# A change to a kernel

A Trainium2 kernel in Tile for eight cores. Each change is traced through the code before it is run; then its result is given, and at the end why.

## The inputs

From the reference program:

~~~python
kernel_name = 'mk_seq_postln_d2_jaxref_r8_2ad373'
~~~

The reference program's inputs, by name, type and shape, before any split over the cores:

~~~text
L0_attn_x: bfloat16 [1, 1024, 256]
L0_attn_Wq: bfloat16 [16, 256, 16]
L0_attn_bq: bfloat16 [16, 16]
L0_attn_Wk: bfloat16 [16, 256, 16]
L0_attn_bk: bfloat16 [16, 16]
L0_attn_Wv: bfloat16 [16, 256, 16]
L0_attn_bv: bfloat16 [16, 16]
L0_attn_Wo: bfloat16 [256, 256]
L0_attn_bo: bfloat16 [256]
L0_ffn_w_router: bfloat16 [8, 256]
L0_ffn_wg: bfloat16 [8, 128, 256]
L0_ffn_wu: bfloat16 [8, 128, 256]
L0_ffn_wd: bfloat16 [8, 256, 128]
L0_ffn_sw_gate: bfloat16 [512, 256]
L0_ffn_sw_up: bfloat16 [512, 256]
L0_ffn_sw_down: bfloat16 [256, 512]
L0_ffn_gate_w: bfloat16 [1, 256]
L1_attn_wq: bfloat16 [256, 256]
L1_attn_wk: bfloat16 [256, 256]
L1_attn_wv: bfloat16 [256, 256]
L1_attn_wo: bfloat16 [256, 256]
L1_ffn_Wg: bfloat16 [256, 4]
L1_ffn_bg: bfloat16 [4]
L1_ffn_W1: bfloat16 [4, 256, 1024]
L1_ffn_W2: bfloat16 [4, 1024, 256]
~~~

## The kernel

This version passes the check below. Parts that the changes do not touch are left out, as marked.

~~~python
import numpy as np
import concourse.bass as bass
from concourse import mybir
F32 = mybir.dt.float32
F16 = mybir.dt.float16
BF16 = mybir.dt.bfloat16
I32 = mybir.dt.int32
AF = mybir.ActivationFunctionType
OP = mybir.AluOpType
AX = mybir.AxisListType
CORES = ("core_a", "core_b", "hbm")
GROUPS = [list(range(8))]
# ... lines 13 to 29 left out
def kernel(tc, ins, outs):
    nc = tc.nc
    out = outs[0]
    V, A, G, PE, SP = nc.vector, nc.scalar, nc.gpsimd, nc.tensor, nc.sync
    rope_d = nc.inline_tensor(_rope_tables(), name="rope_tables")
    PSUM = bass.MemoryType.PSUM
    with (
        tc.tile_pool(name="consts", bufs=1) as cp,
        tc.tile_pool(name="work", bufs=1) as wp,
        tc.tile_pool(name="pt", bufs=3) as ptp,
        tc.tile_pool(name="ps_s", bufs=2, space=PSUM) as ps_s,
        tc.tile_pool(name="ps_acc", bufs=1, space=PSUM) as ps_acc,
        tc.tile_pool(name="ps_m", bufs=2, space=PSUM) as ps_m,
        tc.manual_schedule(engines={mybir.EngineType.PE, mybir.EngineType.Activation, mybir.EngineType.DVE, mybir.EngineType.SP}),
    ):
        x_sb = cp.tile([128, 8, 256], BF16, name="x_sb")
        xv = ins["L0_attn_x"][0].rearrange("(t p) c -> p t c", p=128)
        wqk = cp.tile([128, 8, 2, 16], BF16, name="wqk")
        wv0 = cp.tile([128, 2, 2, 16], BF16, name="wv0")
        bvb = cp.tile([128, 32], BF16, name="bvb")
        brow = cp.tile([128, 128], BF16, name="brow")
        SP.dma_start(out=x_sb[:, 0:4, :], in_=xv[:, 0:4, :])
        scratch = cp.tile([128, 512], BF16, name="scratch")
# ... lines 53 to 55 left out
        SP.dma_start(out=wqk[:, 0:4:2].rearrange("p h k d -> p h (k d)"), in_=ins["L0_attn_Wq"].rearrange("h (p k) d -> p h (k d)", p=128))
        SP.dma_start(out=wqk[:, 4:8:2].rearrange("p h k d -> p h (k d)"), in_=ins["L0_attn_Wk"].rearrange("h (p k) d -> p h (k d)", p=128))
        bcols = brow[0:1, :].rearrange("o (j h d) -> o j h d", j=2, h=2)
        SP.dma_start(out=bcols[:, 0, :, 0:16], in_=ins["L0_attn_bq"][:, :].rearrange("(o h) d -> o h d", o=1))
        SP.dma_start(out=bcols[:, 1, :, 0:16], in_=ins["L0_attn_bk"][:, :].rearrange("(o h) d -> o h d", o=1))
        SP.dma_start(out=x_sb[:, 4:8, :], in_=xv[:, 4:8, :])
        SP.dma_start(out=wv0[:].rearrange("p h k d -> p h (k d)"), in_=ins["L0_attn_Wv"].rearrange("h (p k) d -> p h (k d)", p=128))
        SP.dma_start(out=bvb[:], in_=ins["L0_attn_bv"][:, :].rearrange("h d -> (h d)").rearrange("(o f) -> o f", o=1).to_broadcast([128, 32]))
        ones_c = cp.tile([128, 1], BF16, name="ones_c")
        V.memset(ones_c[:], 1.0)
        warm = cp.tile([128, 1], F32, name="warm")
        A.activation(warm[:], scratch[:, 0:1], AF.Exp)
        qbd0 = cp.tile([128, 2, 1024], F16, name="qbd0")
        kT = cp.tile([128, 1024], F16, name="kT")
        V.memset(kT[:], 0.0)
        V.memset(qbd0[:], 0.0)
        idb = cp.tile([128, 128], BF16, name="idb")
        G.memset(idb[:], 1.0)
        G.affine_select(out=idb[:], in_=idb[:], pattern=[[-1, 128]], base=0, channel_multiplier=1, compare_op=OP.is_equal, fill=0.0)
        v0 = wp.tile([128, 8, 2, 17], F16, name="v0")
        G.memset(v0[:], 1.0)
        tri = cp.tile([128, 128], BF16, name="tri")
        G.memset(tri[:], 1.0)
        G.affine_select(out=tri[:], in_=tri[:], pattern=[[1, 128]], base=0, channel_multiplier=-1, compare_op=OP.is_ge, fill=0.0)
        idh = cp.tile([128, 128], F16, name="idh")
        G.tensor_copy(idh[:], idb[:])
        hm = cp.tile([128, 8, 128], F16, name="hm")
        G.memset(hm[:], 1.0)
        G.affine_select(out=hm[:], in_=hm[:], pattern=[[-16, 8], [0, 128]], base=0, channel_multiplier=1, compare_op=OP.is_ge, fill=0.0)
        G.affine_select(out=hm[:], in_=hm[:], pattern=[[16, 8], [0, 128]], base=15, channel_multiplier=-1, compare_op=OP.is_ge, fill=0.0)
        hmask = hm[:, :, 0]
        ones_r = cp.tile([1, 128], BF16, name="ones_r")
        G.memset(ones_r[:], 1.0)
        mhalf = cp.tile([128, 1], F32, name="mhalf")
        G.memset(mhalf[:], -0.5)
        idf = cp.tile([128, 128], F32, name="idf")
        G.tensor_copy(idf[:], idb[:])
        def pe_warm(n, cols, src=None):
            src = scratch if src is None else src
            ps = ps_s.tile([128, 2, 512], F32, tag="s", name="pwarm")
            for _ in range(n):
                PE.matmul(ps[:, 0, 0:cols], lhsT=src[:, 0:128], rhs=src[:, 0:cols], start=True, stop=True)
        pe_warm(5, 512)
        wg_n = cp.tile([128, 8, 256], BF16, name="wg_n")
        wu_n = cp.tile([128, 8, 256], BF16, name="wu_n")
        wd_n = cp.tile([128, 8, 2, 128], BF16, name="wd_n")
        sg_n = cp.tile([128, 4, 256], BF16, name="sg_n")
        su_n = cp.tile([128, 4, 256], BF16, name="su_n")
        sd_n = cp.tile([128, 2, 4, 128], BF16, name="sd_n")
        SP.dma_start(out=sg_n[:], in_=ins["L0_ffn_sw_gate"].rearrange("(b p) h -> p b h", p=128))
        SP.dma_start(out=su_n[:], in_=ins["L0_ffn_sw_up"].rearrange("(b p) h -> p b h", p=128))
        SP.dma_start(out=sd_n[:], in_=ins["L0_ffn_sw_down"].rearrange("(j p) (b i) -> p j b i", p=128, b=4))
        SP.dma_start(out=wg_n[:], in_=ins["L0_ffn_wg"].rearrange("e i h -> i e h"))
        SP.dma_start(out=wu_n[:], in_=ins["L0_ffn_wu"].rearrange("e i h -> i e h"))
        for e in range(0, 8, 4):
            SP.dma_start(out=wd_n[:, e:e + 4].rearrange("p e j i -> p (e j) i"), in_=ins["L0_ffn_wd"][e:e + 4].rearrange("e (j p) i -> p (e j) i", p=128))
        pid = SP.partition_id()
        x_own = cp.tile([128, 256], BF16, name="x_own")
        SP.dma_start(out=x_own[:], in_=ins["L0_attn_x"][0, bass.ds(pid * 128, 128), :])
        rope = cp.tile([128, 2, 128], F32, name="rope")
        SP.dma_start(out=rope[:], in_=rope_d[bass.ds(pid * 128, 128), :].rearrange("p (a t) -> p a t", a=2))
        wo0 = cp.tile([128, 2, 256], BF16, name="wo0")
        SP.dma_start(out=wo0[:], in_=ins["L0_attn_Wo"].rearrange("(k p) n -> p k n", p=128))
        bo = cp.tile([1, 256], BF16, name="bo")
        SP.dma_start(out=bo[:], in_=ins["L0_attn_bo"][:].rearrange("(o f) -> o f", o=1))
        router_n = cp.tile([9, 256], BF16, name="router_n")
        SP.dma_start(out=router_n[0:8, :], in_=ins["L0_ffn_w_router"][:, :])
        SP.dma_start(out=router_n[8:9, :], in_=ins["L0_ffn_gate_w"][:, :])
        l1n = {}
# ... lines 125 to 134 stand in the diff
            ps = ps_m.tile([128, len(blocks), 128], BF16, tag="m", name="tp")
            for i, b in enumerate(blocks):
                PE.transpose(ps[:, i, :], b, idb[:])
            copy(dst, ps[:])
        def vcopy(o, i):
            V.tensor_copy(o, i)
        def acopy(o, i):
            A.copy(o, i)
        def normalize(acc, dst, n):
            r = wp.tile([128, n], F32, name="rden", bufs=2)
            V.reciprocal(r[:], acc[:, :, 16])
            V.tensor_tensor(dst, acc[:, :, 0:16], r[:].unsqueeze(2).to_broadcast([128, n, 16]), op=OP.mult)
        def peaks(nq, nk, n):
            pn = ps_acc.tile([16, 2, 128], F32, tag="acc", name="pn")
            PE.matmul(pn[0:n, 0, :], lhsT=nq, rhs=idb[:], start=True, stop=True)
            PE.matmul(pn[0:n, 1, :], lhsT=nk, rhs=idb[:], start=True, stop=True)
            return pn
        def exceeds(pn, n, name):
            mx = wp.tile([16, 2], F32, name=name + "_mx")
            V.tensor_reduce(mx[0:n], pn[0:n], axis=AX.X, op=OP.max)
            big = wp.tile([16, 1], BF16, name=name + "_big")
            V.tensor_scalar(big[0:n], mx[0:n, 0:1], mx[0:n, 1:2], 16.0 * SAFE_SQ, op0=OP.mult, op1=OP.is_gt)
            pc = ps_acc.tile([1, 1], F32, tag="acc", name="pcnt")
            PE.matmul(pc[:], lhsT=big[0:n], rhs=ones_c[0:n, :], start=True, stop=True)
# ... lines 159 to 166 stand in the diff
                V.tensor_copy(s[:], ps[:])
            else:
                V.tensor_tensor(s[:], ps[:], mask, op=OP.add)
            m = wp.tile([128, 1], F32, name="x_m")
            V.tensor_reduce(m[:], s[:], axis=AX.X, op=OP.max)
            V.tensor_scalar(m[:], m[:], -0.25, None, op0=OP.mult)
            p = wp.tile([128, 8, 128], BF16, name="x_p")
            A.activation(p[:].rearrange("p a b -> p (a b)"), s[:], AF.Exp, bias=m[:], scale=0.25)
            pT = wp.tile([128, 8, 128], BF16, name="x_pT")
            transpose_blocks([p[:, i, :] for i in range(8)], pT[:], vcopy)
            a = ps_m.tile([128, 1, 17], F32, tag="m", name="x_a")
            for i in range(8):
                PE.matmul(a[:, 0, :], lhsT=pT[:, i, :], rhs=values(i), start=i == 0, stop=i == 7)
            normalize(a[:], dst.unsqueeze(1), 1)
        bqk = cp.tile([128, 1], F32, name="bqk")
        wqc = cp.tile([128, 2, 8, 16], BF16, name="wqc")
        xT = wp.tile([128, 2, 1024], BF16, name="xT")
        def x_transposes(half):
            ps = []
            for k in range(2):
                p = ps_s.tile([128, 4, 128], BF16, tag="s", name="xtp") if half == 0 else ps_acc.tile([128, 4, 128], BF16, tag=("acc", "acc2")[k], name="xtp1")
                for t in range(4):
                    PE.transpose(p[:, t, :], x_sb[:, 4 * half + t, k:256:2], idb[:])
                ps.append(p)
            for k in range(2):
                (acopy if k else vcopy)(xT[:, k, 512 * half:512 * half + 512], ps[k][:].rearrange("p t c -> p (t c)"))
        def qk(c0, n):
            pq = ps_m.tile([128, n], F32, tag="m", name="pq")
# ... lines 195 to 197 left out
        def values(half):
            pv = ps_m.tile([128, 4, 2, 16], F32, tag="m", name="pv")
            for t in range(4):
                tok = slice(512 * half + 128 * t, 512 * half + 128 * t + 128)
                for k in range(2):
                    PE.matmul(pv[:, t], lhsT=xT[:, k, tok], rhs=wv0[:, :, k, :], start=k == 0, stop=k == 1)
            V.tensor_tensor(v0[:, 4 * half:4 * half + 4, :, 0:16], pv[:], bvb[:].rearrange("p (h d) -> p h d", h=2).unsqueeze(1).to_broadcast([128, 4, 2, 16]), op=OP.add)
        def put_k(c0, ps):
            V.tensor_scalar(kT[0:64, c0:c0 + ps.shape[1]], ps[64:128, :], bqk[64:128, :], None, op0=OP.add)
        def put_q(h, c0, ps, eng):
            r = slice(32 * h, 32 * h + 32)
            dst, src = qbd0[r, h, c0:c0 + ps.shape[1]], ps[r, :]
            if eng is A:
                A.activation(dst, src, AF.Identity, bias=bqk[r, :])
            else:
                V.tensor_scalar(dst, src, bqk[r, :], None, op0=OP.add)
        segs = [[(0, 0, 4)], [(1, 1, 3), (3, 3, 1)], [(2, 2, 2), (6, 6, 2)], [(5, 5, 3), (7, 7, 1)], [(4, 4, 4)], [(0, 4, 4)], [(1, 4, 4)], [(2, 4, 4)], [(3, 4, 4)]]
        acc0 = [ps_acc.tile([128, 4, 2, 17], F32, tag="acc", name="acc0a"), ps_acc.tile([128, 4, 2, 17], F32, tag="acc2", name="acc0b")]
# ... lines 216 to 218 left out
        def scores0(i):
            sts[i] = st = ps_s.tile([128, 2, 512], F32, tag="s", name="st")
            off = 0
            for kb, qb, n in segs[i]:
                for h in range(2):
                    PE.matmul(st[:, h, off:off + 128 * n], lhsT=kT[:, 128 * kb:128 * kb + 128], rhs=qbd0[:, h, 128 * qb:128 * (qb + n)], start=True, stop=True)
                off += 128 * n
        def exps0(i):
            pts[i] = pt = ptp.tile([128, 2, 4, 128], BF16, tag="pt", name="pt")
            A.activation(pt[:].rearrange("p h s q -> p h (s q)"), sts[i][:], AF.Exp, scale=0.25)
            slot = 0
            for kb, qb, n in segs[i]:
                if kb == qb:
                    V.tensor_tensor(pt[:, :, slot, :], pt[:, :, slot, :], tri[:].unsqueeze(1).to_broadcast([128, 2, 128]), op=OP.mult)
                slot += n
        def apply0(i):
            todo = []
            slot = 0
            for kb, qb, n in segs[i]:
                todo += [(kb == qb + j, slot + j, kb, qb + j) for j in range(n)]
                slot += n
            for _, sl, kb, qb in sorted(todo):
                g = qb // 4
                for h in range(2):
                    left[g] -= 1
                    PE.matmul(
                        acc0[g][:, qb % 4, h, :], lhsT=pts[i][:, h, sl, :], rhs=v0[:, kb, h, :],
                        start=seen[g], stop=left[g] == 0, skip_group_check=True,
# ... lines 247 to 255 left out
        jobs = [
# ... lines 257 to 260 left out
        for k in range(2):
            jobs.append(([wg_n[:, e, k * 128:(k + 1) * 128] for e in range(8)], wgT[:, k]))
        for k in range(2):
            jobs.append(([wu_n[:, e, k * 128:(k + 1) * 128] for e in range(8)], wuT[:, k]))
        for b in range(2):
            jobs.append(([wd_n[:, 4 * b + e, j, :] for e in range(4) for j in range(2)], wdT[:, 4 * b:4 * b + 4].rearrange("p e j i -> p (e j) i")))
        part = {}
        def half_job(i, p):
            blocks, dst = jobs[i]
            if p == 0:
                part[i] = ps_m.tile([128, 8, 128], BF16, tag="m", name="tp")
            for j in range(4 * p, 4 * p + 4):
                PE.transpose(part[i][:, j, :], blocks[j], idb[:])
# ... lines 274 to 279 stand in the diff
        V.tensor_copy(wqc[:].rearrange("p k j d -> p j k d"), wqk[:])
        V.tensor_copy(bqk[:], pb[:])
        pqa, pqb = qk(0, 256), qk(256, 256)
        put_k(0, pqa[:])
        put_q(0, 256, pqb[:], A)
        put_q(0, 0, pqa[:], V)
        put_q(1, 256, pqb[:], A)
        put_q(1, 0, pqa[:], V)
        A.activation(kT[0:64, 256:512], pqb[64:128, :], AF.Identity, bias=bqk[64:128, :])
        x_transposes(1)
        scores0(0)
        pqc = qk(512, 512)
        put_k(512, pqc[:])
        put_q(0, 512, pqc[:], V)
        exps0(0)
# ... lines 295 to 381 stand in the diff
            SP.dma_start(out=w1[:, e], in_=ins["L1_ffn_W1"][e].rearrange("(k p) h -> p k h", p=128))
        for e in range(4):
            SP.dma_start(out=w2[:, e], in_=ins["L1_ffn_W2"][e].rearrange("(b p) d -> p b d", p=128))
        def to_T(src16, name):
            ps = ps_m.tile([128, 2, 128], F16, tag="m", name="xps")
            for k in range(2):
                PE.transpose(ps[:, k, :], src16[:, k * 128:(k + 1) * 128], idh[:])
            t = wp.tile([128, 2, 128], F16, name=name)
            V.tensor_copy(t[:], ps[:])
            return t
        def layer_norm(r, name, full=True):
# ... lines 393 to 398 left out
            V.tensor_scalar(ve[:], mv[:, 1:2], 1e-5, None, op0=OP.add)
            G.tensor_tensor(rstd[:], ve[:], mhalf[:], op=OP.pow)
            hi = wp.tile([128, 256], F16 if full else BF16, name=name + "h")
            V.tensor_scalar(hi[:], r, mv[:, 0:1], rstd[:], op0=OP.subtract, op1=OP.mult)
            if not full:
                return hi
            nmr = wp.tile([128, 1], F32, name="nmr")
            V.tensor_scalar(nmr[:], mv[:, 0:1], rstd[:], -1.0, op0=OP.mult, op1=OP.mult)
            xT = to_T(hi[:], name + "T")
            x32 = wp.tile([128, 256], F32, name=name)
            A.activation(x32[:], r, AF.Identity, bias=nmr[:], scale=rstd[:])
            lo = wp.tile([128, 256], F16, name=name + "l")
            V.tensor_tensor(lo[:], x32[:], hi[:], op=OP.subtract)
            return hi, x32, lo, xT
# ... lines 413 to 425 stand in the diff
            pg = ps_s.tile([128, 2, 4, 128], F32, tag="s", name="pg")
            gT, uT = (sgT, suT) if c == 0 else (wgT[:, :, 4 * c - 4:4 * c], wuT[:, :, 4 * c - 4:4 * c])
            for j, wT in ((0, gT), (1, uT)):
                for e in range(4):
                    for k in range(2):
                        PE.matmul(pg[:, j, e, :], lhsT=wT[:, k, e, :], rhs=x1T[:, k, :], start=k == 0, stop=k == 1)
            pgs.append(pg)
        sils, hus = [], []
        def silu_up(c):
            sil = wp.tile([128, 4, 128], F32, name="sil", bufs=2)
            sils.append(sil)
            A.activation(sil[:], pgs[c][:, 0], AF.Silu)
            hu = wp.tile([128, 4, 128], F32, name="hu", bufs=2)
            hus.append(hu)
            V.tensor_tensor(hu[:], pgs[c][:, 1], sil[:], op=OP.mult)
        pcs, hcs = [], []
        def spread(c):
            pc = ps_m.tile([128, 4, 128], F32, tag="m", name="pc")
            pcs.append(pc)
            for e in range(4 if c else 1):
                col = 4 * c - 4 + e if c else 8
                PE.matmul(pc[:, e, :], lhsT=comb[:, col:col + 1].to_broadcast([128, 128]), rhs=idh[:], start=True, stop=True)
        def combine(c):
            hc = wp.tile([128, 4, 128], F16, name="hc", bufs=2)
            hcs.append(hc)
            V.tensor_tensor(hc[:], hus[c][:], pcs[c][:] if c else pcs[c][:, 0:1, :].to_broadcast([128, 4, 128]), op=OP.mult)
# ... lines 452 to 455 left out
        acc_f = ps_acc.tile([128, 256], F32, tag="acc2", name="acc_f")
        gate_up(0)
        x1lT = to_T(x1l[:], "x1lT")
        lg = ps_m.tile([128, 9], F32, tag="m", name="lg")
        for i, (xt, k) in enumerate(((x1T, 0), (x1T, 1), (x1lT, 0), (x1lT, 1))):
            PE.matmul(lg[:], lhsT=xt[:, k, :], rhs=wrT[:, k, :], start=i == 0, stop=i == 3)
        top = wp.tile([128, 8], F32, name="top")
        V.max(top[:], lg[:, 0:8])
        nm = wp.tile([128, 1], F32, name="nm")
        V.tensor_scalar(nm[:], top[:, 0:1], top[:, 1:2], -0.5, op0=OP.add, op1=OP.mult)
        msk = wp.tile([128, 9], F32, name="msk")
        G.memset(msk[:, 8:9], 0.5)
# ... lines 468 to 497 stand in the diff
            G.memset(t[:], 0.0)
            for k in range(2):
# ... lines 500 to 506 stand in the diff
            for j, w in enumerate((l1T[n][:], l1T[n + "r"])):
                for k in range(2):
                    PE.matmul(pa[:, j, :], lhsT=w[:, k, 128 * g:128 * g + 128], rhs=x2T[:, k, :], start=k == 0, stop=k == 1)
            t1 = wp.tile([128, 2, 128], F32, name="rt1", bufs=2)
            V.tensor_tensor(t1[:], pa[:], rope[:], op=OP.mult)
            V.tensor_tensor(dst, t1[:, 0, :], t1[:, 1, :], op=OP.add)
        kR = wp.tile([128, 2, 128], F16, name="kR")
# ... lines 514 to 521 stand in the diff
        pvv = ps_s.tile([128, 256], F32, tag="s", name="pvv")
# ... lines 523 to 557 stand in the diff
            st = ps_s.tile([128, 8, 128], F32, tag="s", name="st1")
            for q in range(2):
                PE.matmul(
                    st[:, 4 * q:4 * q + 4, :].rearrange("p h q -> p (h q)"), lhsT=k_all[:, g, kb, :],
                    rhs=qbd[:, g, 4 * q:4 * q + 4, :].rearrange("p h q -> p (h q)"), start=True, stop=True,
                )
            pt1[i] = ptp.tile([128, 8, 128], BF16, tag="pt", name="pt1")
            A.activation(pt1[i][:], st[:], AF.Exp, scale=0.25)
        def apply1(i):
            g, kb = divmod(i, 8)
            for h in range(8):
                PE.matmul(
                    acc1[g][:, h, :], lhsT=pt1[i][:, h, :], rhs=v_all[:, g, kb, 17 * h:17 * h + 17],
                    start=kb == 0 and h == 0, stop=kb == 7 and h == 7, skip_group_check=True,
                )
            if kb == 7:
                normalize(acc1[g][:], y1[:, 128 * g:128 * g + 128].rearrange("p (h d) -> p h d", h=8), 8)
        scores1(0)
        scores1(1)
# ... lines 577 to 603 stand in the diff
        def expert_in(e):
            ph = ps_s.tile([128, 8, 128], F32, tag="s", name="ph")
            for b in range(8):
                for k in range(2):
                    PE.matmul(ph[:, b, :], lhsT=w1[:, e, k, 128 * b:128 * b + 128], rhs=x3T[:, k, :], start=k == 0, stop=k == 1)
            h1s[e] = wp.tile([128, 8, 128], F16, name="h1", bufs=2)
            A.activation(h1s[e][:], ph[:], AF.Gelu)
        ys = wp.tile([128, 4, 256], F16, name="ys")
        def expert_out(e):
# ... lines 613 to 653 stand in the diff
        expert_in(2)
        A.copy(ys[:, 0, :], acc_y[0][:, 0, :])
        expert_out(1)
        expert_in(3)
        A.copy(ys[:, 1, :], acc_y[0][:, 1, :])
# ... lines 659 to 687 stand in the diff
        with tc.collective(replica_groups=GROUPS, shared_outs=[fin_all[:]], sems=1) as cc:
            (recv,) = cc.sems
            inc = cc.remote_dma_broadcast_einops(fin_all[:], fin[:], remote_sem=recv, repeat="R p f -> S p R f")
            cc.wait_inc(recv, inc, acquire=[fin_all[:]])
        SP.dma_start(out=out[0].rearrange("(r p) f -> p r f", p=128), in_=fin_all[:])
~~~

## The check

Each version is built for the chip and then run in the instruction-level simulator with its race detector on. The run must end, and the outputs must be finite and agree with the reference within bounds. A version can fail by a data race, a semaphore race, a deadlock, NaN or inf, wrong values, a read of memory that it has not written, or a refusal by the build. The simulator fills memory that was never written with NaN and refuses most reads of bytes that still belong to an earlier tile. Tile gives a tile its slot at its first write; tiles of one tag take their slots in the order in which the code first writes them, while other ready work may be reordered; a deadlock over slots is found when the kernel is built.

## Change 1, to the kernel above

~~~diff
--- before.py
+++ after.py
@@ -125,10 +125,12 @@
         for n in ("wk", "wv", "wq", "wo"):
             l1n[n] = cp.tile([128, 2, 256], BF16, name=n + "_n")
             SP.dma_start(out=l1n[n][:], in_=ins["L1_attn_" + n].rearrange("(b p) c -> p b c", p=128))
-        wgr = cp.tile([128, 2, 4], BF16, name="wgr")
-        SP.dma_start(out=wgr[:], in_=ins["L1_ffn_Wg"].rearrange("(k p) e -> p k e", p=128))
-        bg = cp.tile([1, 4], BF16, name="bg")
-        SP.dma_start(out=bg[:], in_=ins["L1_ffn_bg"][:].rearrange("(o f) -> o f", o=1))
+        wgr = cp.tile([128, 2, 8], BF16, name="wgr")
+        G.memset(wgr[:], 0.0)
+        SP.dma_start(out=wgr[:, :, 0:4], in_=ins["L1_ffn_Wg"].rearrange("(k p) e -> p k e", p=128))
+        bg = cp.tile([1, 8], BF16, name="bg")
+        G.memset(bg[:], -3.0e38)
+        SP.dma_start(out=bg[:, 0:4], in_=ins["L1_ffn_bg"][:].rearrange("(o f) -> o f", o=1))
         w1 = cp.tile([128, 4, 2, 1024], BF16, name="w1")
         w2 = cp.tile([128, 4, 8, 256], BF16, name="w2")
         def transpose_blocks(blocks, dst, copy):
@@ -159,8 +161,7 @@
             fl = wp.tile([1, 1], I32, name=name)
             V.tensor_scalar(fl[:], pc[:], 0.5, None, op0=OP.is_gt)
             return fl
-        def exact_head(scores, values, dst, mask):
-            ps = ps_s.tile([128, 1024], F32, tag="s", name="x_ps")
+        def exact_head(ps, scores, values, dst, mask):
             scores(ps)
             s = wp.tile([128, 1024], F32, name="x_s")
             if mask is None:
@@ -274,6 +275,12 @@
             if p:
                 V.tensor_copy(dst, part[i][:])
         y_mine = wp.tile([128, 8, 32], F16, name="y_mine")
+        sq = wp.tile([128, 3, 1024], BF16, name="sq")
+        srcs = (qbd0[:, 0, :], qbd0[:, 1, :], kT[:])
+        def square(half):
+            for i in range(3):
+                sl = slice(512 * half, 512 * half + 512)
+                G.tensor_tensor(sq[:, i, sl], srcs[i][:, sl], srcs[i][:, sl], op=OP.mult)
         x_transposes(0)
         pb = ps_m.tile([128, 1], F32, tag="m", name="pb")
         PE.matmul(pb[:], lhsT=brow[:], rhs=ones_c[:], start=True, stop=True)
@@ -295,87 +302,84 @@
         put_q(1, 512, pqc[:], A)
         scores0(1)
         exps0(1)
+        square(0)
         values(0)
         scores0(2)
         exps0(2)
+        square(1)
+        half_job(0, 0)
+        half_job(0, 1)
         apply0(0)
         values(1)
         scores0(3)
         exps0(3)
         apply0(1)
-        sq = wp.tile([128, 3, 1024], BF16, name="sq")
-        srcs = (qbd0[:, 0, :], qbd0[:, 1, :], kT[:])
-        def square(i):
-            G.tensor_tensor(sq[:, i, :], srcs[i], srcs[i], op=OP.mult)
         def norms0(ts):
             for t in ts:
                 tok = slice(128 * t, 128 * t + 128)
                 for h in range(2):
                     PE.matmul(pn0[:, t, h:h + 1], lhsT=sq[:, h, tok], rhs=ones_c[:], start=True, stop=True)
                 PE.matmul(pn0[:, t, 2:4], lhsT=sq[:, 2, tok], rhs=hm[:, 0:4:2, 0], start=True, stop=True)
-        for i in range(3):
-            square(i)
         scores0(4)
         exps0(4)
         apply0(2)
-        half_job(0, 0)
+        half_job(1, 0)
         scores0(5)
         exps0(5)
         apply0(3)
-        half_job(0, 1)
+        half_job(1, 1)
         normalize(acc0[0][:].rearrange("p q h d -> p (q h) d"), y_mine[:, 0:4].rearrange("p q (h d) -> p (q h) d", h=2), 8)
         pn0 = ps_acc.tile([128, 8, 4], F32, tag="acc", name="pn0")
         scores0(6)
         exps0(6)
         apply0(4)
-        half_job(1, 0)
+        half_job(2, 0)
         scores0(7)
         exps0(7)
+        norms0(range(0, 8))
         apply0(5)
-        half_job(1, 1)
+        half_job(2, 1)
+        nqk = wp.tile([128, 4], BF16, name="nqk")
+        V.tensor_reduce(nqk[:], pn0[:].rearrange("p t j -> p j t"), axis=AX.X, op=OP.max)
         scores0(8)
         exps0(8)
-        norms0(range(0, 8))
-        nqk = wp.tile([128, 4], BF16, name="nqk")
-        V.tensor_reduce(nqk[:], pn0[:].rearrange("p t j -> p j t"), axis=AX.X, op=OP.max)
+        pn = peaks(nqk[:, 0:2], nqk[:, 2:4], 2)
         apply0(6)
-        half_job(2, 0)
-        half_job(2, 1)
+        half_job(3, 0)
+        half_job(3, 1)
         apply0(7)
-        pn = peaks(nqk[:, 0:2], nqk[:, 2:4], 2)
-        half_job(3, 0)
+        flag0 = exceeds(pn, 2, "flag0")
+        po = ps_s.tile([128, 256], F32, tag="s", name="po")
+        PE.matmul(po[:], lhsT=ones_r[:], rhs=bo[:], start=True, stop=False)
+        PE.matmul(po[:], lhsT=idb[:], rhs=x_own[:], start=False, stop=False)
         apply0(8)
-        half_job(3, 1)
         normalize(acc0[1][:].rearrange("p q h d -> p (q h) d"), y_mine[:, 4:8].rearrange("p q (h d) -> p (q h) d", h=2), 8)
-        flag0 = exceeds(pn, 2, "flag0")
         with tc.If(nc.values_load(flag0[:], min_val=0, max_val=1) == 1):
             ahead = wp.tile([128, 1024], F32, name="ahead")
             G.iota(ahead[:], pattern=[[1, 1024]], base=0, channel_multiplier=-1, allow_small_or_imprecise_dtypes=True)
             first = wp.tile([128, 8], F32, name="first")
             G.iota(first[:], pattern=[[128, 8]], base=0, channel_multiplier=0, allow_small_or_imprecise_dtypes=True)
             hide = wp.tile([128, 1024], F32, name="hide")
+            ps = ps_s.tile([128, 1024], F32, tag="s", name="x_ps")
             with tc.For_i(0, 8, 1) as qb:
                 V.tensor_scalar(hide[:], ahead[:], first[:, bass.ds(qb, 1)], -1.0e30, op0=OP.is_gt, op1=OP.mult)
                 for h in range(2):
                     def scores(ps, h=h):
                         for c in range(2):
                             PE.matmul(ps[:, 512 * c:512 * c + 512], lhsT=qbd0[:, h, bass.ds(qb * 128, 128)], rhs=kT[:, 512 * c:512 * c + 512], start=True, stop=True)
-                    exact_head(scores, lambda i, h=h: v0[:, i, h, :], y_mine[:].rearrange("p q f -> p (q f)")[:, bass.ds(qb * 32 + 16 * h, 16)], hide[:])
+                    exact_head(ps, scores, lambda i, h=h: v0[:, i, h, :], y_mine[:].rearrange("p q f -> p (q f)")[:, bass.ds(qb * 32 + 16 * h, 16)], hide[:])
         A.activation(warm[:], mhalf[:], AF.Silu)
         y_all = wp.tile([128, 8, 32], F16, name="y_all")
         with tc.collective(replica_groups=GROUPS, shared_outs=[y_all[:]], sems=1) as cc:
             (recv,) = cc.sems
             inc = cc.remote_dma_broadcast_einops(y_all[:], y_mine[:], remote_sem=recv, rearrange="R p S f -> S p R f")
             cc.wait_inc(recv, inc, acquire=[y_all[:]])
-        for blocks, dst, c in ((jobs[4] + (vcopy,)), (jobs[5] + (acopy,)), (jobs[6] + (vcopy,))):
-            transpose_blocks(blocks, dst, c)
         psr = ps_m.tile([128, 2, 10], BF16, tag="m", name="psr")
         for k in range(2):
             PE.transpose(psr[:, k, 0:9], router_n[:, k * 128:(k + 1) * 128], idb[0:9, 0:9])
         A.copy(wrT[:], psr[:, :, 0:9])
-        po = ps_acc.tile([128, 256], F32, tag="acc", name="po")
-        PE.matmul(po[:], lhsT=ones_r[:], rhs=bo[:], start=True, stop=False)
-        PE.matmul(po[:], lhsT=idb[:], rhs=x_own[:], start=False, stop=False)
+        transpose_blocks(*jobs[4], vcopy)
+        transpose_blocks(*jobs[5], acopy)
         G.tensor_copy(w1[0:1, :, 0, 0:1], y_all[0:1, 0:1, 0:1].to_broadcast([1, 4, 1]))
         G.tensor_copy(w2[0:1, :, 0, 0:1], y_all[0:1, 0:1, 0:1].to_broadcast([1, 4, 1]))
         for e in range(4):
@@ -413,13 +417,12 @@
         y0T = to_T(y_all[:].rearrange("p r f -> p (r f)"), "y0T")
         for k in range(2):
             PE.matmul(po[:], lhsT=y0T[:, k, :], rhs=wo0[:, k, :], start=False, stop=k == 1)
-        transpose_blocks(*jobs[7], acopy)
-        transpose_blocks(*jobs[8], acopy)
+        transpose_blocks(*jobs[6], acopy)
         l1T = {}
-        def l1_transpose(n):
+        def l1_transpose(n, copy=acopy):
             l1T[n] = wp.tile([128, 2, 256], BF16, name=n + "T")
-            transpose_blocks([l1n[n][:, b, k * 128:(k + 1) * 128] for k in range(2) for b in range(2)], l1T[n][:].rearrange("p k (b i) -> p k b i", b=2).rearrange("p k b i -> p (k b) i"), acopy)
-        pe_warm(6, 128)
+            transpose_blocks([l1n[n][:, b, k * 128:(k + 1) * 128] for k in range(2) for b in range(2)], l1T[n][:].rearrange("p k (b i) -> p k b i", b=2).rearrange("p k b i -> p (k b) i"), copy)
+        pe_warm(10, 128)
         x1h, x1, x1l, x1T = layer_norm(po[:], "x1")
         pgs = []
         def gate_up(c):
@@ -468,30 +471,31 @@
         V.tensor_scalar(msk[:, 0:8], lg[:, 0:8], top[:, 1:2], 0.5, op0=OP.is_ge, op1=OP.mult)
         gate_up(1)
         silu_up(0)
-        l1_transpose("wk")
         th = wp.tile([128, 9], F32, name="th")
         A.activation(th[:, 0:8], lg[:, 0:8], AF.Tanh, bias=nm[:])
         A.activation(th[:, 8:9], lg[:, 8:9], AF.Tanh, scale=0.5)
         comb = wp.tile([128, 9], F16, name="comb")
         V.scalar_tensor_tensor(comb[:], th[:], 1.0, msk[:], op0=OP.add, op1=OP.mult)
+        spread(0)
         PE.matmul(acc_f[:], lhsT=idh[:], rhs=x1h[:], start=True, stop=False)
         PE.matmul(acc_f[:], lhsT=idh[:], rhs=x1l[:], start=False, stop=False)
-        spread(0)
         combine(0)
+        silu_up(1)
         gate_up(2)
-        silu_up(1)
-        l1_transpose("wq")
         spread(1)
         combine(1)
+        transpose_blocks(*jobs[7], acopy)
+        silu_up(2)
         down(0)
-        silu_up(2)
+        transpose_blocks(*jobs[8], acopy)
         spread(2)
         combine(2)
         down(1)
-        for n in ("wv", "wo"):
-            l1_transpose(n)
+        l1_transpose("wk")
+        l1_transpose("wq")
         A.activation(warm[:], sils[-1][:, 0, 0:1], AF.Exp)
         down(2)
+        l1_transpose("wv")
         for n in ("wk", "wq"):
             t = wp.tile([128, 2, 16, 16], BF16, name=n + "R")
             src = l1T[n][:].rearrange("p k (h d) -> p k h d", d=16)
@@ -500,7 +504,7 @@
                 G.tensor_scalar(t[:, k, :, 0:4], src[:, k, :, 4:8], -1.0, None, op0=OP.mult)
                 G.tensor_copy(t[:, k, :, 4:8], src[:, k, :, 0:4])
             l1T[n + "r"] = t[:].rearrange("p k h d -> p k (h d)")
-        pe_warm(16, 128)
+        pe_warm(14, 128)
         x2h, x2, x2l, x2T = layer_norm(acc_f[:], "x2")
         def rope_T(n, dst, g):
             pa = ps_m.tile([128, 2, 128], F32, tag="m", name="pa")
@@ -514,8 +518,8 @@
         qR = wp.tile([128, 2, 128], F16, name="qR")
         sq1 = wp.tile([128, 2, 2, 128], BF16, name="sq1")
         k_all = wp.tile([128, 2, 8, 128], F16, name="k_all")
-        v_all = wp.tile([128, 2, 8, 144], F16, name="v_all")
-        v1 = wp.tile([128, 2, 144], F16, name="v1")
+        v_all = wp.tile([128, 2, 8, 136], F16, name="v_all")
+        v1 = wp.tile([128, 2, 136], F16, name="v1")
         qbd = wp.tile([128, 2, 8, 128], F16, name="qbd")
         G.memset(v1[:], 1.0)
         rope_T("wk", kR[:, 0, :], 0)
@@ -523,35 +527,37 @@
         for k in range(2):
             PE.matmul(pvv[:], lhsT=x2T[:, k, :], rhs=l1T["wv"][:, k, :], start=k == 0, stop=k == 1)
         for g in range(2):
-            A.copy(v1[:, g, 0:136].rearrange("p (h d) -> p h d", h=8)[:, :, 0:16], pvv[:, 128 * g:128 * g + 128].rearrange("p (h d) -> p h d", h=8))
+            A.copy(v1[:, g, :].rearrange("p (h d) -> p h d", h=8)[:, :, 0:16], pvv[:, 128 * g:128 * g + 128].rearrange("p (h d) -> p h d", h=8))
         rope_T("wk", kR[:, 1, :], 1)
-        V.tensor_tensor(sq1[:, 0], kR[:], kR[:], op=OP.mult)
-        pkn = ps_m.tile([128, 2, 8], F32, tag="m", name="pkn")
-        for g in range(2):
-            PE.matmul(pkn[:, g, :], lhsT=sq1[:, 0, g, :], rhs=hmask, start=True, stop=True)
-        V.tensor_scalar(v1[:, :, 136:144], pkn[:], 60000.0, None, op0=OP.min)
-        with tc.collective(replica_groups=GROUPS, shared_outs=[k_all[:], v_all[:]], sems=4) as cc:
+        kn_own = wp.tile([128, 16], F16, name="kn_own")
+        kn_all = wp.tile([128, 8, 16], F16, name="kn_all")
+        def add_norms(j, src):
+            pkn = ps_m.tile([128, 2, 8], F32, tag="m", name="pkn")
+            V.tensor_tensor(sq1[:, j], src[:], src[:], op=OP.mult)
+            for g in range(2):
+                PE.matmul(pkn[:, g, :], lhsT=sq1[:, j, g, :], rhs=hmask, start=True, stop=True)
+            return pkn[:].rearrange("p g h -> p (g h)")
+        def q_side(g):
+            rope_T("wq", qR[:, g, :], g)
+            V.tensor_tensor(qbd[:, g], qR[:, g:g + 1, :].to_broadcast([128, 8, 128]), hm[:], op=OP.mult)
+        q_side(0)
+        V.tensor_scalar(kn_own[:], add_norms(0, kR), 60000.0, None, op0=OP.min)
+        with tc.collective(replica_groups=GROUPS, shared_outs=[k_all[:], v_all[:], kn_all[:]], sems=5) as cc:
             s = cc.sems
             incs = []
             for g in range(2):
                 incs.append(cc.remote_dma_broadcast_einops(k_all[:, g], kR[:, g, :], remote_sem=s[2 * g], repeat="R p f -> S p R f"))
                 incs.append(cc.remote_dma_broadcast_einops(v_all[:, g], v1[:, g, :], remote_sem=s[2 * g + 1], repeat="R p f -> S p R f"))
+            incs.append(cc.remote_dma_broadcast_einops(kn_all[:], kn_own[:], remote_sem=s[4], repeat="R p f -> S p R f"))
             for g in range(2):
                 cc.wait_inc(s[2 * g], incs[2 * g], acquire=[k_all[:, g]])
                 cc.wait_inc(s[2 * g + 1], incs[2 * g + 1], acquire=[v_all[:, g]])
-        for g in range(2):
-            rope_T("wq", qR[:, g, :], g)
-            V.tensor_tensor(qbd[:, g], qR[:, g:g + 1, :].to_broadcast([128, 8, 128]), hm[:], op=OP.mult)
-        V.tensor_tensor(sq1[:, 1], qR[:], qR[:], op=OP.mult)
-        pqn = ps_m.tile([128, 2, 8], F32, tag="m", name="pqn")
-        for g in range(2):
-            PE.matmul(pqn[:, g, :], lhsT=sq1[:, 1, g, :], rhs=hmask, start=True, stop=True)
+            cc.wait_inc(s[4], incs[4], acquire=[kn_all[:]])
         qn = wp.tile([128, 16], BF16, name="qn")
-        V.tensor_copy(qn[:], pqn[:].rearrange("p g h -> p (g h)"))
-        pe_warm(20, 128)
+        pe_warm(12, 128)
         y1 = wp.tile([128, 256], F16, name="y1")
         acc1 = [ps_acc.tile([128, 8, 17], F32, tag="acc", name="acc1a"), ps_acc.tile([128, 8, 17], F32, tag="acc2", name="acc1b")]
-        kn = wp.tile([128, 2, 8], BF16, name="kn")
+        kn = wp.tile([128, 16], BF16, name="kn")
         pt1 = {}
         def scores1(i):
             g, kb = divmod(i, 8)
@@ -577,27 +583,37 @@
         for i in range(16):
             if i + 2 < 16:
                 scores1(i + 2)
+            if i == 15:
+                pe_warm(8, 128)
             apply1(i)
+            if i == 1:
+                q_side(1)
+            if i == 3:
+                V.tensor_copy(qn[:], add_norms(1, qR))
+                l1_transpose("wo", vcopy)
             if i == 9:
-                V.tensor_reduce(kn[:], v_all[:, :, :, 136:144].rearrange("p g r h -> p g h r"), axis=AX.X, op=OP.max)
-                pn1 = peaks(qn[:], kn[:].rearrange("p g h -> p (g h)"), 16)
+                V.tensor_reduce(kn[:], kn_all[:].rearrange("p r h -> p h r"), axis=AX.X, op=OP.max)
+                pn1 = peaks(qn[:], kn[:], 16)
             if i == 11:
                 flag1 = exceeds(pn1, 16, "flag1")
+        pe_warm(6, 128)
         with tc.If(nc.values_load(flag1[:], min_val=0, max_val=1) == 1):
+            ps = ps_s.tile([128, 1024], F32, tag="s", name="x_ps")
             with tc.For_i(0, 8, 1) as h:
                 for g in range(2):
                     def scores(ps, g=g):
                         for c in range(2):
                             PE.matmul(ps[:, 512 * c:512 * c + 512], lhsT=qbd[:, g].rearrange("p h q -> p (h q)")[:, bass.ds(h * 128, 128)], rhs=k_all[:, g, 4 * c:4 * c + 4, :].rearrange("p r t -> p (r t)"), start=True, stop=True)
-                    exact_head(scores, lambda i, g=g: v_all[:, g, i, bass.ds(h * 17, 17)], y1[:, bass.ds(h * 16 + 128 * g, 16)], None)
+                    exact_head(ps, scores, lambda i, g=g: v_all[:, g, i, bass.ds(h * 17, 17)], y1[:, bass.ds(h * 16 + 128 * g, 16)], None)
         A.activation(warm[:], mhalf[:], AF.Gelu)
         po1 = ps_acc.tile([128, 256], F32, tag="acc", name="po1")
         PE.matmul(po1[:], lhsT=idh[:], rhs=x2h[:], start=True, stop=False)
         PE.matmul(po1[:], lhsT=idh[:], rhs=x2l[:], start=False, stop=False)
         y1T = to_T(y1[:], "y1T")
+        pe_warm(6, 128)
         for k in range(2):
             PE.matmul(po1[:], lhsT=y1T[:, k, :], rhs=l1T["wo"][:, k, :], start=False, stop=k == 1)
-        pe_warm(16, 128)
+        pe_warm(20, 128)
         x3h, x3, x3l, x3T = layer_norm(po1[:], "x3")
         acc_y = [ps_acc.tile([128, 2, 256], F32, tag="acc", name="acc_y0"), ps_acc.tile([128, 2, 256], F32, tag="acc2", name="acc_y1")]
         phs, h1s = {}, {}
@@ -613,41 +629,36 @@
             for b in range(8):
                 PE.matmul(acc_y[e // 2][:, e % 2, :], lhsT=h1s[e][:, b, :], rhs=w2[:, e, b, :], start=b == 0, stop=b == 7)
         x3lT = to_T(x3l[:], "x3lT")
-        lg1 = ps_m.tile([128, 4], F32, tag="m", name="lg1")
+        lg1 = ps_m.tile([128, 8], F32, tag="m", name="lg1")
         for i, (xt, k) in enumerate(((x3T, 0), (x3T, 1), (x3lT, 0), (x3lT, 1))):
             PE.matmul(lg1[:], lhsT=xt[:, k, :], rhs=wgr[:, k, :], start=i == 0, stop=False)
         PE.matmul(lg1[:], lhsT=ones_r[:], rhs=bg[:], start=False, stop=True)
         expert_in(0)
-        l8 = wp.tile([128, 8], F32, name="l8")
-        G.memset(l8[:, 4:8], -3.0e38)
-        V.tensor_copy(l8[:, 0:4], lg1[:])
         top1 = wp.tile([128, 8], F32, name="top1")
-        V.max(top1[:], l8[:])
+        V.max(top1[:], lg1[:])
         nm1 = wp.tile([128, 1], F32, name="nm1")
         V.tensor_scalar(nm1[:], top1[:, 0:1], top1[:, 1:2], -0.5, op0=OP.add, op1=OP.mult)
-        asg = wp.tile([128, 4], F32, name="asg")
-        V.tensor_scalar(asg[:], l8[:, 0:4], top1[:, 1:2], None, op0=OP.is_ge)
-        dd = wp.tile([128, 4], F32, name="dd")
-        V.tensor_scalar(dd[:], l8[:, 0:4], nm1[:], None, op0=OP.add)
         pen = wp.tile([128, 4], F32, name="pen")
-        V.tensor_scalar(pen[:], asg[:], 1.0e30, -1.0e30, op0=OP.mult, op1=OP.add)
+        V.tensor_scalar(pen[:], lg1[:, 0:4], top1[:, 1:2], -1.0e30, op0=OP.is_lt, op1=OP.mult)
         key = wp.tile([128, 4], F32, name="key")
-        V.tensor_tensor(key[:], dd[:], pen[:], op=OP.add)
+        V.scalar_tensor_tensor(key[:], lg1[:, 0:4], nm1[:], pen[:], op0=OP.add, op1=OP.add)
         key_all = wp.tile([128, 8, 4], F32, name="key_all")
         with tc.collective(replica_groups=GROUPS, shared_outs=[key_all[:]], sems=1) as cc:
             (recv,) = cc.sems
             inc = cc.remote_dma_broadcast_einops(key_all[:], key[:], remote_sem=recv, repeat="R p f -> S p R f")
             cc.wait_inc(recv, inc, acquire=[key_all[:]])
-        th1 = wp.tile([128, 4], F32, name="th1")
-        A.activation(th1[:], dd[:], AF.Tanh)
         kb_src = wp.tile([128, 4, 128], F32, name="kb_src")
         V.tensor_copy(kb_src[:], key[:].unsqueeze(2).to_broadcast([128, 4, 128]))
-        pw = wp.tile([128, 4], F32, name="pw")
-        V.tensor_scalar(pw[:], th1[:], 0.5, 0.5, op0=OP.mult, op1=OP.add)
-        expert_in(1)
+        th1 = wp.tile([128, 4], F32, name="th1")
+        A.activation(th1[:], lg1[:, 0:4], AF.Tanh, bias=nm1[:])
+        asg = wp.tile([128, 4], F32, name="asg")
+        V.tensor_scalar(asg[:], lg1[:, 0:4], top1[:, 1:2], 0.5, op0=OP.is_ge, op1=OP.mult)
+        pa = wp.tile([128, 4], F32, name="pa_w")
+        V.scalar_tensor_tensor(pa[:], th1[:], 1.0, asg[:], op0=OP.add, op1=OP.mult)
         pkb = ps_m.tile([128, 4, 128], F32, tag="m", name="pkb")
         for e in range(4):
             PE.transpose(pkb[:, e, :], kb_src[:, e, :], idf[:])
+        expert_in(1)
         own = wp.tile([128, 4, 128], F32, name="own")
         V.tensor_copy(own[:], pkb[:])
         expert_out(0)
@@ -659,29 +670,28 @@
         expert_out(2)
         A.copy(ys[:, 2, :], acc_y[1][:, 0, :])
         cmp = wp.tile([128, 8, 4, 128], BF16, name="cmp")
-        def compare(eng, r0, r1):
-            eng.tensor_tensor(
-                cmp[:, r0:r1], key_all[:, r0:r1, :].unsqueeze(3).to_broadcast([128, r1 - r0, 4, 128]),
-                own[:].unsqueeze(1).to_broadcast([128, r1 - r0, 4, 128]), op=OP.is_gt,
+        cnt = ps_m.tile([128, 4], F32, tag="m", name="cnt")
+        for r in range(0, 8, 2):
+            V.tensor_tensor(
+                cmp[:, r:r + 2], key_all[:, r:r + 2, :].unsqueeze(3).to_broadcast([128, 2, 4, 128]),
+                own[:].unsqueeze(1).to_broadcast([128, 2, 4, 128]), op=OP.is_gt,
             )
-        for r in range(0, 8, 2):
-            compare(V, r, r + 2)
-        cnt = ps_m.tile([128, 4], F32, tag="m", name="cnt")
+        def count(rs):
+            for r in rs:
+                for e in range(4):
+                    PE.matmul(cnt[:, e:e + 1], lhsT=cmp[:, r, e, :], rhs=ones_c[:], start=r == 0 and e == 0, stop=r == 7 and e == 3, skip_group_check=True)
+        count(range(0, 4))
         expert_out(3)
         A.copy(ys[:, 3, :], acc_y[1][:, 1, :])
         pr = ps_s.tile([128, 256], F32, tag="s", name="pr")
         PE.matmul(pr[:], lhsT=idh[:], rhs=x3h[:], start=True, stop=False)
         PE.matmul(pr[:], lhsT=idh[:], rhs=x3l[:], start=False, stop=False)
+        count(range(4, 8))
+        gate = wp.tile([128, 4], F32, name="gate")
+        V.scalar_tensor_tensor(gate[:], cnt[:], 255.5, pa[:], op0=OP.is_lt, op1=OP.mult)
+        dg = wp.tile([128, 4, 128], F16, name="dg")
         for e in range(4):
-            for r in range(8):
-                PE.matmul(cnt[:, e:e + 1], lhsT=cmp[:, r, e, :], rhs=ones_c[:], start=r == 0, stop=r == 7)
-        sel = wp.tile([128, 4], F32, name="sel")
-        V.scalar_tensor_tensor(sel[:], cnt[:], 255.5, asg[:], op0=OP.is_lt, op1=OP.mult)
-        gate = wp.tile([128, 4], F32, name="gate")
-        V.tensor_tensor(gate[:], sel[:], pw[:], op=OP.mult)
-        dg = wp.tile([128, 4, 128], F16, name="dg")
-        V.tensor_tensor(dg[:], idh[:].unsqueeze(1).to_broadcast([128, 4, 128]), gate[:].unsqueeze(2).to_broadcast([128, 4, 128]), op=OP.mult)
-        for e in range(4):
+            V.tensor_scalar(dg[:, e, :], idh[:], gate[:, e:e + 1], None, op0=OP.mult)
             PE.matmul(pr[:], lhsT=dg[:, e, :], rhs=ys[:, e, :], start=False, stop=e == 3)
         fin = layer_norm(pr[:], "fin", False)
         fin_all = wp.tile([128, 8, 256], BF16, name="fin_all")
~~~

### Trace

1. The diff, hunk by hunk.
- wgr and bg widen from 4 to 8 columns; Pool memsets, then DMAs into 0:4.
- exact_head takes its PSUM tile `ps` as an argument.
- sq, srcs and square move up and split by half.
- Layer 0: the half_job, norms0 and peaks order changes; po moves from tag "acc" to tag "s" ahead of the If; x_ps is made once per If.
- jobs[6], [7], [8] and the l1_transposes move; the pe_warm counts change.
- The gate_up, silu_up, spread and combine order changes.
- v1 and v_all shrink from 144 to 136; kn_own and kn_all are new, with a fifth semaphore; the q work is split by g.
- Loop over i: q_side(1), qn and the "wo" transpose move inside it.
- Router 1: l8, dd and sel go; pen, key, pa and gate are fused; cnt is one accumulation group; dg is written per e.

2. Padding of the router. `G.memset(bg[:], -3.0e38)` lies within bf16 range (about 3.39e38). The memset covers all 8 columns and the DMA overwrites 0:4; both name the same tile, so Tile orders them. lg1[:, 4:8] gets x·0 four times plus 1·(-3e38): finite. V.max then reads 8 written columns from PSUM, and its top two come from the four real logits. No inf arises.

3. Does square read unwritten halves? square(0) follows put_k(0), the put_q calls at columns 0 and 256, and the A write of `kT[0:64, 256:512]`; columns 0:512 are complete. square(1) follows put_k(512) and both put_q(.., 512). The Pool operands are all SBUF. norms0 reads sq[:, 0..2] only after both halves have been issued, and Tile tracks that.

4. Tag "acc", one slot. The order of first writes is xtp1, acc0a, pn0, pn, pcnt, acc1a. Group 0 has query blocks 0 to 3, which occur in segs 0, 1 and 2; apply0(2) ends it. normalize(acc0[0]) comes after apply0(3), and norms0 now comes after exps0(7), later still. nqk is reduced before `pn = peaks(...)`, so pn0 is freed. exceeds reads pn before pcnt is written. Each release precedes the next first write, so no cycle forms.

5. Tag "s", two slots of two banks. po comes after st8. It needs st7's slot, freed by exps0(7), which is earlier on ScalarE. po keeps its slot through the If. Could x_ps then starve? It takes st8's slot, freed by exps0(8). Both heads and all eight trips use that one tile: the second head's scores wait for the V read of s, a tracked hazard on the same tile, and the back edge is a full barrier. Afterwards pwarm takes the slot of x_ps, and pg0 takes pwarm's or po's. pg1 needs the other, which layer_norm's reads of po free, and those precede gate_up(1). pg2 follows silu_up(0) and silu_up(1). The banks total 4 + 2 + 2 = 8, as before.

6. Is the open po group damaged? It starts with bo and adds x_own, and y0T closes it after the collective. A start clears only its own bank, and no other tile holds po's banks meanwhile. The sum survives.

7. Tag "m" and the jobs. The indices run from 0 to 8, and the last six printed jobs are wg, wu and wd in pairs; the first entries are left out, so this rests on job 8 being used as the last. Halves 0 to 3 run before the If, 4 and 5 after the collective, and 6 before layer_norm, all before gate_up(1). Jobs 7 and 8 (wd) precede down(1) and down(2) respectively. pc0 is freed by combine(0), then spread(1) and job 7 take slots; job 8 needs one more, which combine(1) has freed. hc2 reuses hc0 after down(0), hu2 reuses hu0 after combine(0).

8. Layer 1 weights: wk, wq and wv are transposed before rope_T and pvv. "wo" comes at i == 3, and po1 reads it after the loop. wkR and wqR are built after their sources.

9. Norms and collective. v1[:, g, :] has 136 = 8·17 columns, and the head slice for h = 7 ends at 136. kn_own is [128,16] and kn_all [128,8,16], matching "R p f -> S p R f". s[0..3] serve k and v, s[4] serves kn, each with its own inc and wait; no semaphore is shared. kn_all is acquired before the reduce at i == 9. The reduce over r leaves 16 columns in g,h order, the order of qn.

10. The loop over 16. scores1(0) and the following calls up to 7 read qbd[:, 0], which q_side(0) writes before the collective. i = 1 issues q_side(1); the first read of qbd[:, 1] is scores1(8), issued at i = 6. qn is written at i = 3 from add_norms(1), when qR has both halves, and peaks reads it at i = 9. acc1a ends at i = 7, so pn1 at i = 9 finds its slot. At i = 15, pwarm needs the slot of st1(14), whose exp was issued at i = 12.

11. Router arithmetic. Old pen was 0 or -1e30; the new `is_lt` times -1.0e30 gives the same, and key equals lg + nm + pen as before. pa = (th + 1)·0.5·mask, which is the old pw·asg. Each scalar_tensor_tensor has at most one PSUM tensor (lg1 or cnt), within the single-PSUM-input limit the Trainium skill's PSUM page gives.

12. cnt: could the columns lose sums? start is set only at r = 0, e = 0. That clears the bank's bits, as the PSUM page states; e = 1, 2, 3 at r = 0 find clear bits and overwrite, and every r from 1 to 7 adds. The two calls cover r 0..3 and 4..7, with no other start in that bank between them. cnt needs lg1's slot or pkb's; lg1's last readers, th1 and asg, and pkb's reader, own, precede it. gate reads after stop.

13. dg[:, e] is written by V before its matmul. ph0 to ph3 and pr alternate over two "s" slots, each freed by its Gelu. Pool touches no PSUM in the new lines.

14. Weighing: no fault was met. The riskiest new access is po held in tag "s" across the If, closed by the single x_ps tile and by layer_norm(po) before gate_up(1). The forecast is a pass, with some doubt left for the omitted lines.

Verdict before the run: it passes the check (chance of passing: 85 in 100).

### Result

The version passed the check.

## Why change 1 passed

A near version deadlocked:

~~~text
concourse.bass_interp.DeadlockException: Deadlock detected!
Tile x_ps_544 (needed by I-525, BassTileConditionalBlock from kernel.py::358) is waiting for a slot of tag 's' of pool 'ps_s' (bufs=2); only 1 of that tag's slots is held (by po_497), but this control-flow block can't start until as many are free as its body uses.
If the tiles on a line above must be live at the same time, raise bufs= for their tag or give some of them another tag.
Core 0, ins I-610, InstActivation from kernel.py::371 deadlocked waiting for instruction I-525, BassTileConditionalBlock from kernel.py::358 to start in instruction I-610
[cut]
~~~

From that version to this one:

~~~diff
--- before.py
+++ after.py
@@ -162,6 +162,5 @@
             V.tensor_scalar(fl[:], pc[:], 0.5, None, op0=OP.is_gt)
             return fl
-        def exact_head(scores, values, dst, mask):
-            ps = ps_s.tile([128, 1024], F32, tag="s", name="x_ps")
+        def exact_head(ps, scores, values, dst, mask):
             scores(ps)
             s = wp.tile([128, 1024], F32, name="x_s")
@@ -362,4 +361,5 @@
             G.iota(first[:], pattern=[[128, 8]], base=0, channel_multiplier=0, allow_small_or_imprecise_dtypes=True)
             hide = wp.tile([128, 1024], F32, name="hide")
+            ps = ps_s.tile([128, 1024], F32, tag="s", name="x_ps")
             with tc.For_i(0, 8, 1) as qb:
                 V.tensor_scalar(hide[:], ahead[:], first[:, bass.ds(qb, 1)], -1.0e30, op0=OP.is_gt, op1=OP.mult)
@@ -368,5 +368,5 @@
                         for c in range(2):
                             PE.matmul(ps[:, 512 * c:512 * c + 512], lhsT=qbd0[:, h, bass.ds(qb * 128, 128)], rhs=kT[:, 512 * c:512 * c + 512], start=True, stop=True)
-                    exact_head(scores, lambda i, h=h: v0[:, i, h, :], y_mine[:].rearrange("p q f -> p (q f)")[:, bass.ds(qb * 32 + 16 * h, 16)], hide[:])
+                    exact_head(ps, scores, lambda i, h=h: v0[:, i, h, :], y_mine[:].rearrange("p q f -> p (q f)")[:, bass.ds(qb * 32 + 16 * h, 16)], hide[:])
         A.activation(warm[:], mhalf[:], AF.Silu)
         y_all = wp.tile([128, 8, 32], F16, name="y_all")
@@ -599,4 +599,5 @@
         pe_warm(6, 128)
         with tc.If(nc.values_load(flag1[:], min_val=0, max_val=1) == 1):
+            ps = ps_s.tile([128, 1024], F32, tag="s", name="x_ps")
             with tc.For_i(0, 8, 1) as h:
                 for g in range(2):
@@ -604,5 +605,5 @@
                         for c in range(2):
                             PE.matmul(ps[:, 512 * c:512 * c + 512], lhsT=qbd[:, g].rearrange("p h q -> p (h q)")[:, bass.ds(h * 128, 128)], rhs=k_all[:, g, 4 * c:4 * c + 4, :].rearrange("p r t -> p (r t)"), start=True, stop=True)
-                    exact_head(scores, lambda i, g=g: v_all[:, g, i, bass.ds(h * 17, 17)], y1[:, bass.ds(h * 16 + 128 * g, 16)], None)
+                    exact_head(ps, scores, lambda i, g=g: v_all[:, g, i, bass.ds(h * 17, 17)], y1[:, bass.ds(h * 16 + 128 * g, 16)], None)
         A.activation(warm[:], mhalf[:], AF.Gelu)
         po1 = ps_acc.tile([128, 256], F32, tag="acc", name="po1")
~~~

The place most likely to break is `po`, now `ps_s.tile([128, 256], F32, tag="s", name="po")`. Its group opens before the first If and closes only with the `y0T` matmuls after the collective, so one of the two "s" slots stays held across the whole block.

The near version differs only in creating `x_ps` inside `exact_head`, which the loop body calls once per head (`for h in range(2)`), so two "s" tiles arise in the block. Its message states the rule: the block "can't start until as many are free as its body uses", and "only 1 of that tag's slots is held (by po_497)". With bufs=2 and one held, one slot is free; the body uses two, one per call, so the block can never start.

The passing version writes `ps = ps_s.tile([128, 1024], F32, tag="s", name="x_ps")` once, before `tc.For_i`, and hands it to both heads. The body then needs one slot, which is free once `exps0(8)` has read the last `st`. Both heads share the tile, and the tracked dependence of the second head's matmuls on the first head's read of `ps` orders them.

In the kernel before the change, `po` was a tag "acc" tile created after the If, so both "s" slots could be free.

On a chip. No chip run of this version is shown, and a pass in the simulator leaves that open.

The trace in hindsight. The forecast was right. Step 5 decided it: `po` keeps its slot and "Both heads and all eight trips use that one tile". It did not state that the block cannot start until as many slots are free as its body uses, which the near version's message shows.

Step 5's "pwarm takes the slot of x_ps, and pg0 takes pwarm's or po's" agrees with the code: `gate_up(0)` comes after `layer_norm(po[:], "x1")`, and its slot is whichever frees first. Its "the V read of s" is a slip of naming: V reads `ps` there and writes `s`, and the second head's matmuls wait for that read of `ps`. 

Step 7 rested in part on left-out lines (the first `jobs` entries). The pass settles that doubt, the slot orders of steps 4, 5, 7 and 10, and the sums of step 12 in the simulator.

To carry over. When a PSUM tile is moved into a tag and stays open across a Tile If, count how many other tiles of that tag the conditional body uses, helper calls included, and check that this many slots remain free beside the held one.
